# A change to a kernel

A Trainium2 kernel in raw Bass. Each change is traced through the code before it is run; then its result is given, and at the end why.

## The inputs

From the reference program:

~~~python
kernel_name = 'mk_audio_tower_d1_tok_audfeat512_r4_8c3b47'
~~~

The reference program's inputs, by name, type and shape:

~~~text
x: float32 [16, 64, 250]
L0_tok_conv_w: float32 [64, 1, 3]
L0_tok_conv_b: float32 [64]
L0_tok_lin_w: float32 [128, 64]
L0_tok_lin_b: float32 [128]
L0_tok_emb: float32 [64, 128]
L0_tok_ln_g: float32 [128]
L0_tok_ln_b: float32 [128]
L0_attn_kernel: float32 [3, 128, 128]
L0_ffn_W1: float32 [128, 128]
L0_ffn_b1: float32 [128]
L0_ffn_W2: float32 [128, 128]
L0_ffn_b2: float32 [128]
~~~

## The kernel

This version passes the check below.

~~~python
from contextlib import ExitStack
import concourse.bass as bass
from concourse import mybir
ALU = mybir.AluOpType
ACT = mybir.ActivationFunctionType
AX_X = mybir.AxisListType.X
F32 = mybir.dt.float32
BF16 = mybir.dt.bfloat16
EPS = 1e-5
SCORE_SCALE = 1.0 / 64 ** 0.5
def audio_tower(nc, x, tok_pack, weights, rows, out):
    NB, C, T = x.shape
    D = out.shape[2]
    H = T // 2
    NP = NB // 2
    DV = D + 1
    BIG = float(4 * T)
    x_pairs = x.rearrange("(k h) c t -> k (h c) t", h=2)
    out_pairs = out.rearrange("(j b) (a p) d -> j p (b a) d", b=2, p=H)
    with ExitStack() as ctx:
        def sb(name, shape, dt=F32):
            return ctx.enter_context(nc.sbuf_tensor(name, shape, dt))
        def sem(name):
            return ctx.enter_context(nc.semaphore(name))
        def bank(name):
            return ctx.enter_context(nc.psum_tensor(name, [128, 512], F32))
        bank_x = [bank("bank_x0"), bank("bank_x1")]
        bank_np, bank_v, bank_s0, bank_s1, bank_at, bank_o = (
            bank("bank_" + n) for n in ("np", "v", "s0", "s1", "at", "o"))
        x_ps = [t[0:H, 0:2 * D].rearrange("p (a d) -> p a d", a=2) for t in bank_x]
        n1t_ps = bank_np[:, 0:T]
        p_ps = bank_np[:, 0:T]
        v_ps = bank_v[0:H, 0:2 * D].rearrange("p (a d) -> p a d", a=2)
        s_ps = [t[0:H, 0:2 * T].rearrange("p (a t) -> p a t", a=2) for t in (bank_s0, bank_s1)]
        at_ps = bank_at[0:H, 0:2 * T].rearrange("p (c s) -> p c s", c=2)
        o_ps = bank_o[0:H, 0:2 * (D + 2)].rearrange("p (a d) -> p a d", a=2)
        sums_ps = bank_v[0:H, 0:T]
        t2_ps = [t[:, 0:2 * T] for t in bank_x]
        f1_ps = [bank_s0[:, 0:2 * T], bank_v[:, 0:2 * T]]
        y_ps = [t[0:H, :].rearrange("p (n d) -> p n d", d=D) for t in (bank_np, bank_at)]
        y_last_ps = bank_x[0][0:H, :].rearrange("p (n d) -> p n d", d=D)
        tok_w = sb("tok_w", [128, 2 * D + 4])
        lin_t = tok_w[:, 0:D]
        emb_b = tok_w[:, D + 4:2 * D + 4]
        conv_b = tok_w[:, D + 3:D + 4]
        lin_c = sb("lin_c", [128, D])
        lin_mean = sb("lin_mean", [128, 1])
        emb_mean = sb("emb_mean", [128, 1])
        emb_c = sb("emb_c", [128, D])
        mean_w = sb("mean_w", [128, H])
        cb_all = sb("cb_all", [H, D])
        cb_rest = sb("cb_rest", [C + 1, D])
        cb_rest2 = sb("cb_rest2", [C + 1, D])
        cb_hi = sb("cb_hi", [C + 1, D], BF16)
        cb_mid = sb("cb_mid", [C + 1, D], BF16)
        cb_rows = sb("cb_rows", [C + 1, D], BF16)
        warm = sb("warm", [128, 64], BF16)
        ones_b = sb("ones_b", [C + 1, H], BF16)
        w_sb = sb("w_sb", [128, 5 * D + 1])
        wq_t, wk_t, w_v, w1_t, w2_t = (w_sb[:, n * D:(n + 1) * D] for n in range(5))
        b1_col = w_sb[:, 5 * D:5 * D + 1]
        qk_w = sb("qk_w", [128, D])
        rows_sb = sb("rows_sb", [H, 3 * D])
        gamma = rows_sb[:, 0:D]
        beta_4, b2_4 = (rows_sb[:, n * D:(n + 1) * D].unsqueeze(1).broadcast_to((H, 4, D)) for n in (1, 2))
        ones_f = sb("ones_f", [H, H])
        ident = sb("ident", [128, 128])
        neg_half = sb("neg_half", [H, 4])
        eps = sb("eps", [H, 4])
        neg_one = sb("neg_one", [H, 4])
        one = sb("one", [H, 4])
        token_row = sb("token_row", [H, T])
        token_col = sb("token_col", [H, 2])
        x_head = sb("x_head", [128, 4, T + 2])
        x_slot = sb("x_slot", [128, T + 2])
        tap0 = sb("tap0", [128, T])
        tap01 = sb("tap01", [128, T])
        xc = sb("xc", [128, T])
        x_first = [sb(f"x_first{p}", [H, 2, D]) for p in range(2)]
        squared = sb("squared", [H, 4, D])
        var_x = sb("var_x", [H, 4])
        var_x_eps = sb("var_x_eps", [H, 4])
        rstd_x = sb("rstd_x", [H, 4])
        scaled = sb("scaled", [H, 4, D])
        h_all = sb("h_all", [H, NB, 2 * D])
        h_pairs = h_all[:, :, :].rearrange("p (k b) d -> p k (b d)", b=2)
        h_tiles = h_all[:, :, :].rearrange("p (k b) (a d) -> p k (b a) d", b=2, a=2)
        hb_all = sb("hb_all", [H, NP, 4, D])
        bn1 = sb("bn1", [H, 4, 6])
        mv1 = sb("mv1", [H, 4, 2])
        var1_eps = sb("var1_eps", [H, 4])
        neg_mean1 = sb("neg_mean1", [H, 4])
        rstd1 = sb("rstd1", [H, 4])
        shift1 = sb("shift1", [H, 4])
        n1 = [sb(f"n1_{p}", [H, 2, D]) for p in range(2)]
        n1t = [sb(f"n1t{p}", [128, T]) for p in range(2)]
        pt = [sb(f"pt{p}", [128, T]) for p in range(2)]
        v_sb = [sb(f"v{p}", [H, 2, DV]) for p in range(2)]
        neg_max = [sb(f"neg_max{p}", [H, 2]) for p in range(2)]
        a_sb = [sb(f"a{p}", [H, 2, T]) for p in range(2)]
        at_sb = [sb(f"at{p}", [H, 2, T]) for p in range(2)]
        row_sum = sb("row_sum", [H, 2])
        sum_diag = sb("sum_diag", [H, T])
        least = sb("least", [H, 1])
        cand0 = sb("cand0", [H, T])
        cand = sb("cand", [H, T])
        c0 = sb("c0", [H, 1])
        keep = sb("keep", [H, 2])
        rinv = sb("rinv", [H, 2])
        rinv_keep = sb("rinv_keep", [H, 2])
        bn2 = sb("bn2", [H, 4, 6])
        mv2 = sb("mv2", [H, 4, 2])
        var2_eps = sb("var2_eps", [H, 4])
        mean2 = sb("mean2", [H, NP, 4])
        rstd2 = sb("rstd2", [H, NP, 4])
        n2 = [sb(f"n2_{p}", [H, 4, D]) for p in range(2)]
        n2t = [sb(f"n2t{p}", [128, 2 * T]) for p in range(2)]
        g_sb = [sb(f"g{p}", [128, 2 * T]) for p in range(2)]
        landed_head = [sem(f"landed_x{k}") for k in range(4)]
        landed_x, landed_tok, landed_w, landed_rows, out_done = (
            sem(n) for n in ("landed_x", "landed_tok", "landed_w", "landed_rows", "out_done"))
        pads_zeroed, roots_consts, ident_zeroed, ident_ready, ones_ready, v_ones, iota_ready, tri_ready = (
            sem(n) for n in ("pads_zeroed", "roots_consts", "ident_zeroed", "ident_ready", "ones_ready",
                             "v_ones", "iota_ready", "tri_ready"))
        mean_w_ready, lin_centred, emb_centred, cb_mm, cb_ready, setup_step, qk_mm, qk_ready = (
            sem(n) for n in ("mean_w_ready", "lin_centred", "emb_centred", "cb_mm", "cb_ready", "setup_step",
                             "qk_mm", "qk_ready"))
        means_step, warm_ready, cb_all_ready, x_first_ready = (
            sem(n) for n in ("means_step", "warm_ready", "cb_all_ready", "x_first_ready"))
        tap0_ready, tap01_ready, conv_ready = (
            sem(n) for n in ("tap0_ready", "tap01_ready", "conv_ready"))
        xvar_ready, xvar_eps_ready, rstd_x_ready, x_scaled, h_ready = (
            sem(n) for n in ("xvar_ready", "xvar_eps_ready",
                             "rstd_x_ready", "x_scaled", "h_ready"))
        bn1_ready, stats1, eps1_ready, negm1_ready, rstd1_ready, shift1_ready, hb_ready = (
            sem(n) for n in ("bn1_ready", "stats1", "eps1_ready", "negm1_ready", "rstd1_ready",
                             "shift1_ready", "hb_ready"))
        stats2, eps2_ready, mean2_ready, rstd2_ready = (
            sem(n) for n in ("stats2", "eps2_ready", "mean2_ready", "rstd2_ready"))
        n2_ready, t2_mm, n2t_ready, f1_mm, gelu_ready, y_mm, y_ready = (
            sem(n) for n in ("n2_ready", "t2_mm", "n2t_ready", "f1_mm", "gelu_ready", "y_mm", "y_ready"))
        x_mm, n1_ready, n1t_mm, n1t_ready, p_mm, p_ready, v_mm, v_ready = (
            sem(n) for n in ("x_mm", "n1_ready", "n1t_mm", "n1t_ready", "p_mm", "p_ready", "v_mm", "v_ready"))
        s_mm, max_ready, exp_ready, at_mm, at_ready, o_mm, rinv_ready, keep_applied, resid_ready, bn2_ready = (
            sem(n) for n in ("s_mm", "max_ready", "exp_ready", "at_mm", "at_ready", "o_mm", "rinv_ready",
                             "keep_applied", "resid_ready", "bn2_ready"))
        sums_diagonal, sums_spread, sums_used, keep_ready = (
            sem(n) for n in ("sums_diagonal", "sums_spread", "sums_used", "keep_ready"))
        def after(value, first):
            return not isinstance(value, int) or value >= first
        block = ctx.enter_context(nc.Block())
        @block.sync
        def _(sp):
            sp.dma_start(x_head[:, 0, 1:T + 1], x_pairs[0]).then_inc(landed_head[0], 16)
            sp.dma_start(x_head[:, 1, 1:T + 1], x_pairs[1]).then_inc(landed_head[1], 16)
            sp.dma_start(w_sb[:, :], weights).then_inc(landed_w, 16)
            sp.dma_start(x_head[:, 2, 1:T + 1], x_pairs[2]).then_inc(landed_head[2], 16)
            sp.dma_start(x_head[:, 3, 1:T + 1], x_pairs[3]).then_inc(landed_head[3], 16)
            sp.dma_start(x_slot[:, 1:T + 1], x_pairs[4]).then_inc(landed_x, 16)
            with sp.Fori(5, NP) as k:
                sp.wait_ge(conv_ready, k)
                sp.dma_start(x_slot[:, 1:T + 1], x_pairs[k]).then_inc(landed_x, 16)
            with sp.Fori(0, NP - 1) as j:
                sp.wait_ge(y_ready, 2 * j + 2)
                sp.dma_start(out_pairs[j], hb_all[:, j, :, :]).then_inc(out_done, 16)
            for b in (NB - 2, NB - 1):
                sp.wait_ge(y_ready, b + 1)
                tiles = slice(2 * (b % 2), 2 * (b % 2) + 2)
                sp.dma_start(out_pairs[NP - 1][:, tiles, :], hb_all[:, NP - 1, tiles, :]).then_inc(out_done, 16)
            sp.wait_ge(out_done, 16 * (NP + 1))
        @block.gpsimd
        def _(pool):
            def first_tap(src):
                pool.tensor_scalar(tap0[:, :], src[:, 0:T], tok_w[:, D:D + 1], conv_b,
                                   ALU.mult, ALU.add).then_inc(tap0_ready, 1)
            def root_x(pair, par=0, m=2):
                tiles, done = slice(2 * par, 2 * par + 2 * m), 2 * pair + par + m
                pool.wait_ge(xvar_ready, 2 * done)
                pool.tensor_tensor(var_x_eps[:, tiles], var_x[:, tiles], eps[:, tiles], ALU.add)\
                    .then_inc(xvar_eps_ready, m)
                pool.wait_ge(xvar_eps_ready, done)
                pool.tensor_tensor(rstd_x[:, tiles], var_x_eps[:, tiles], neg_half[:, tiles], ALU.pow)\
                    .then_inc(rstd_x_ready, m)
            def root_1(pair, par=0, m=2):
                tiles, done = slice(2 * par, 2 * par + 2 * m), 2 * pair + par + m
                pool.wait_ge(stats1, done)
                pool.tensor_tensor(var1_eps[:, tiles], mv1[:, tiles, 1], eps[:, tiles], ALU.add).then_inc(eps1_ready, m)
                if after(pair, 1):
                    pool.tensor_tensor(neg_mean1[:, tiles], mv1[:, tiles, 0], neg_one[:, tiles], ALU.mult)\
                        .then_inc(negm1_ready, m)
                pool.wait_ge(eps1_ready, done)
                if after(done, 3):
                    pool.wait_ge(n1_ready, done - 2)
                pool.tensor_tensor(rstd1[:, tiles], var1_eps[:, tiles], neg_half[:, tiles], ALU.pow)\
                    .then_inc(rstd1_ready, m)
                if after(pair, 1):
                    pool.wait_ge(negm1_ready, done - 2)
                    pool.wait_ge(rstd1_ready, done)
                    pool.tensor_tensor(shift1[:, tiles], neg_mean1[:, tiles], rstd1[:, tiles], ALU.mult)\
                        .then_inc(shift1_ready, m)
            def root_2(k):
                pool.wait_ge(stats2, k + 1)
                pool.tensor_tensor(var2_eps[:, :], mv2[:, :, 1], eps[:, :], ALU.add).then_inc(eps2_ready, 1)
                pool.tensor_tensor(mean2[:, k, :], mv2[:, :, 0], one[:, :], ALU.mult).then_inc(mean2_ready, 1)
                pool.wait_ge(eps2_ready, k + 1)
                pool.tensor_tensor(rstd2[:, k, :], var2_eps[:, :], neg_half[:, :], ALU.pow).then_inc(rstd2_ready, 1)
            def add_beta(k):
                pool.wait_ge(x_scaled, 2 * k + 2)
                pool.tensor_tensor(h_tiles[:, k, :, :], scaled[:, :, :], beta_4, ALU.add).then_inc(h_ready, 2)
            def add_b2(k):
                pool.wait_ge(resid_ready, 2 * k + 2)
                pool.tensor_tensor(hb_all[:, k, :, :], h_tiles[:, k, :, :], b2_4, ALU.add).then_inc(hb_ready, 1)
            pool.memset(x_head[:, :, 0:1], 0.0).then_inc(pads_zeroed, 1)
            pool.memset(x_head[:, :, T + 1:T + 2], 0.0).then_inc(pads_zeroed, 1)
            pool.memset(x_slot[:, 0:1], 0.0).then_inc(pads_zeroed, 1)
            pool.memset(x_slot[:, T + 1:T + 2], 0.0).then_inc(pads_zeroed, 1)
            pool.memset(neg_half[:, :], -0.5).then_inc(roots_consts, 1)
            pool.memset(eps[:, :], EPS).then_inc(roots_consts, 1)
            pool.memset(neg_one[:, :], -1.0).then_inc(roots_consts, 1)
            pool.memset(one[:, :], 1.0).then_inc(roots_consts, 1)
            pool.memset(ident[:, :], 0.0).then_inc(ident_zeroed, 1)
            for p in range(2):
                pool.memset(v_sb[p][:, :, D:DV], 1.0).then_inc(v_ones, 1)
            pool.wait_ge(ident_zeroed, 1)
            pool.affine_select(out=ident[:, :], in_=ident[:, :], compare_op=ALU.not_equal, fill=1.0,
                               base=0, pattern=[[-1, 128]], channel_multiplier=1).then_inc(ident_ready, 1)
            pool.wait_ge(pads_zeroed, 4)
            pool.wait_ge(landed_tok, 16)
            pool.wait_ge(landed_head[0], 16)
            first_tap(x_head[:, 0, :])
            pool.iota(token_row[:, :], pattern=[[1, T]], base=0, channel_multiplier=0,
                      allow_small_or_imprecise_dtypes=True).then_inc(iota_ready, 1)
            pool.iota(token_col[:, :], pattern=[[H, 2]], base=0, channel_multiplier=1,
                      allow_small_or_imprecise_dtypes=True).then_inc(iota_ready, 1)
            pool.wait_ge(tap01_ready, 1)
            pool.wait_ge(landed_head[1], 16)
            first_tap(x_head[:, 1, :])
            pool.wait_ge(roots_consts, 4)
            root_x(0, 0, 1)
            root_x(0, 1, 1)
            root_1(0, 0, 1)
            root_x(1, 0, 1)
            root_1(0, 1, 1)
            pool.wait_ge(tap01_ready, 2)
            pool.wait_ge(landed_head[2], 16)
            first_tap(x_head[:, 2, :])
            root_x(1, 1, 1)
            root_1(1, 0, 1)
            pool.wait_ge(landed_head[3], 16)
            pool.wait_ge(tap01_ready, 3)
            first_tap(x_head[:, 3, :])
            root_1(1, 1, 1)
            root_x(2)
            pool.wait_ge(landed_rows, 16)
            add_beta(2)
            pool.wait_ge(landed_x, 16)
            pool.wait_ge(tap01_ready, 4)
            first_tap(x_slot)
            pool.wait_ge(landed_w, 16)
            for w in (w1_t, w2_t):
                pool.affine_select(out=w, in_=w, compare_op=ALU.is_ge, fill=0.0, base=0,
                                   pattern=[[1, D]], channel_multiplier=-1).then_inc(tri_ready, 1)
            with pool.Fori(1, NP - 4) as k:
                root_1(k + 1)
                root_x(k + 2)
                pool.wait_ge(landed_x, 16 * k + 16)
                pool.wait_ge(tap01_ready, k + 4)
                add_beta(k + 2)
                first_tap(x_slot)
                root_2(k - 1)
            for k in range(NP - 4, NP - 2):
                root_1(k + 1)
                root_x(k + 2)
                add_beta(k + 2)
                root_2(k - 1)
            root_1(NP - 1)
            root_2(NP - 3)
            add_b2(0)
            add_b2(1)
            root_2(NP - 2)
            add_b2(2)
            root_2(NP - 1)
            with pool.Fori(3, NP) as k:
                add_b2(k)
        @block.tensor
        def _(pe):
            def turn_n1(b, par):
                pe.wait_ge(n1_ready, b + 1)
                for a in range(2):
                    last = nc.tensor.transpose(n1t_ps[:, a * H:(a + 1) * H], n1[par][:, a, :], ident[0:H, 0:H])
                last.then_inc(n1t_mm, 1)
            def queries(b, par):
                pe.wait_ge(n1t_ready, b + 1)
                nc.tensor.matmul(p_ps, qk_w[:, :], n1t[par][:, :], start=True, stop=True).then_inc(p_mm, 1)
            def values(b, par):
                for a in range(2):
                    last = nc.tensor.matmul(v_ps[:, a, :], n1t[par][:, a * H:(a + 1) * H], w_v,
                                            start=True, stop=True)
                last.then_inc(v_mm, 1)
            def scores(b, par):
                pe.wait_ge(p_ready, b + 1)
                for a in range(2):
                    last = nc.tensor.matmul(s_ps[par][:, a, :], pt[par][:, a * H:(a + 1) * H], n1t[par][:, :],
                                            start=True, stop=True)
                last.then_inc(s_mm, 1)
            def turn_a(b, par):
                pe.wait_ge(exp_ready, b + 1)
                for a in range(2):
                    for c in range(2):
                        last = nc.tensor.transpose(at_ps[:, c, a * H:(a + 1) * H],
                                                   a_sb[par][:, a, c * H:(c + 1) * H], ident[0:H, 0:H])
                last.then_inc(at_mm, 1)
            def attend(b, par):
                pe.wait_ge(at_ready, b + 1)
                if after(b, 1):
                    pe.wait_ge(resid_ready, b)
                for a in range(2):
                    for c in range(2):
                        last = nc.tensor.matmul(o_ps[:, a, 0:DV], at_sb[par][:, c, a * H:(a + 1) * H],
                                                v_sb[par][:, c, :], start=(c == 0), stop=(c == 1))
                last.then_inc(o_mm, 1)
            def project(pair):
                pe.wait_ge(conv_ready, pair + 1)
                for a in range(2):
                    for par in range(2):
                        half = slice(par * C, (par + 1) * C)
                        nc.tensor.matmul(x_ps[par][:, a, :], xc[half, a * H:(a + 1) * H], lin_c[half, :],
                                         start=True, stop=False)
                    for par in range(2):
                        last = nc.tensor.matmul(x_ps[par][:, a, :], ones_b[:, 0:H], cb_rows[:, :],
                                                start=False, stop=True)
                        if a == 1:
                            last.then_inc(x_mm, 1)
            def keep_warm(count):
                for _ in range(count):
                    nc.tensor.matmul(bank_o[0:64, :], warm[:, :], warm[:, :].unsqueeze(1).broadcast_to((128, 8, 64)),
                                     start=True, stop=True)
            pe.wait_ge(warm_ready, 1)
            keep_warm(9)
            pe.wait_ge(ones_ready, 2)
            pe.wait_ge(mean_w_ready, 2)
            pe.wait_ge(emb_centred, 1)
            nc.tensor.matmul(bank_s0[0:H, 0:D], mean_w[:, :], emb_c[:, :], start=True, stop=True)\
                .then_inc(cb_mm, 1)
            keep_warm(1)
            pe.wait_ge(lin_centred, 1)
            pe.wait_ge(conv_ready, 1)
            for par in range(2):
                half = slice(par * C, (par + 1) * C)
                for a in range(2):
                    last = nc.tensor.matmul(x_ps[par][:, a, :], xc[half, a * H:(a + 1) * H], lin_c[half, :],
                                            start=True, stop=True)
                last.then_inc(x_mm, 1)
            pe.wait_ge(landed_w, 16)
            nc.tensor.matmul(bank_v[:, 0:D], wq_t, wk_t, start=True, stop=True).then_inc(qk_mm, 1)
            keep_warm(5)
            pe.wait_ge(cb_ready, 3)
            pe.wait_ge(x_first_ready, 2)
            project(1)
            keep_warm(9)
            pe.wait_ge(ident_ready, 1)
            turn_n1(0, 0)
            pe.wait_ge(qk_ready, 1)
            queries(0, 0)
            values(0, 0)
            scores(0, 0)
            turn_n1(1, 1)
            queries(1, 1)
            values(1, 1)
            pe.wait_ge(x_scaled, 4)
            project(2)
            turn_a(0, 0)
            scores(1, 1)
            turn_n1(2, 0)
            pe.wait_ge(v_ready, 2)
            pe.wait_ge(sums_diagonal, 1)
            nc.tensor.matmul(sums_ps, ones_f[:, :], sum_diag[:, :], start=True, stop=True).then_inc(sums_spread, 1)
            pe.wait_ge(v_ones, 2)
            attend(0, 0)
            pe.wait_ge(sums_used, 1)
            with pe.Fori(1, NP - 2) as k:
                queries(2 * k, 0)
                values(2 * k, 0)
                pe.wait_ge(x_scaled, 2 * k + 4)
                project(k + 2)
                turn_a(2 * k - 1, 1)
                scores(2 * k, 0)
                turn_n1(2 * k + 1, 1)
                attend(2 * k - 1, 1)
                queries(2 * k + 1, 1)
                values(2 * k + 1, 1)
                turn_a(2 * k, 0)
                scores(2 * k + 1, 1)
                turn_n1(2 * k + 2, 0)
                attend(2 * k, 0)
            for b in range(NB - 4, NB - 1):
                queries(b, b % 2)
                values(b, b % 2)
                turn_a(b - 1, 1 - b % 2)
                scores(b, b % 2)
                turn_n1(b + 1, 1 - b % 2)
                attend(b - 1, 1 - b % 2)
            def turn_n2(j, par):
                pe.wait_ge(n2_ready, j + 1)
                if after(j, 2):
                    pe.wait_ge(n2t_ready, j - 1)
                for n in range(4):
                    last = nc.tensor.transpose(t2_ps[par][:, n * H:(n + 1) * H], n2[par][:, n, :], ident[0:H, 0:H])
                last.then_inc(t2_mm, 1)
            def up(j, par):
                pe.wait_ge(n2t_ready, j + 1)
                if after(j, 2):
                    pe.wait_ge(gelu_ready, j - 1)
                nc.tensor.matmul(f1_ps[par], w1_t, n2t[par][:, :], start=True, stop=True).then_inc(f1_mm, 1)
            def down(j, par, banks=None):
                pe.wait_ge(gelu_ready, j + 1)
                if after(j, 2):
                    pe.wait_ge(y_ready, 2 * j - 2)
                for n in range(4):
                    bank = banks[n // 2] if banks else y_ps[par]
                    last = nc.tensor.matmul(bank[:, n, :], g_sb[par][:, n * H:(n + 1) * H], w2_t,
                                            start=True, stop=True)
                    if n % 2:
                        last.then_inc(y_mm, 1)
            queries(NB - 1, 1)
            values(NB - 1, 1)
            turn_n2(0, 0)
            turn_a(NB - 2, 0)
            scores(NB - 1, 1)
            turn_n2(1, 1)
            attend(NB - 2, 0)
            pe.wait_ge(tri_ready, 2)
            up(0, 0)
            turn_a(NB - 1, 1)
            up(1, 1)
            attend(NB - 1, 1)
            turn_n2(2, 0)
            down(0, 0)
            turn_n2(3, 1)
            up(2, 0)
            down(1, 1)
            with pe.Fori(1, NP // 2 - 1) as m:
                turn_n2(2 * m + 2, 0)
                up(2 * m + 1, 1)
                down(2 * m, 0)
                turn_n2(2 * m + 3, 1)
                up(2 * m + 2, 0)
                down(2 * m + 1, 1)
            up(NP - 1, 1)
            down(NP - 2, 0)
            down(NP - 1, 1, (y_ps[1], y_last_ps))
        @block.scalar
        def _(act):
            act.dma_start(tok_w[:, :], tok_pack).then_inc(landed_tok, 16)
            act.dma_start(rows_sb[:, :], rows.broadcast_to((H, 3 * D))).then_inc(landed_rows, 16)
            def squares(n, src=x_ps):
                nc.scalar.activation(squared[:, n, :], src[n // 2][:, n % 2, :], ACT.Square, scale=float(D) ** -0.5,
                                     accum_out=var_x[:, n:n + 1]).then_inc(xvar_ready, 1)
            def normalize_1(pair, par):
                act.wait_ge(shift1_ready, 2 * pair - 1 + par)
                for a in range(2):
                    n = 2 * par + a
                    last = nc.scalar.activation(n1[par][:, a, :], h_pairs[:, pair, n * D:(n + 1) * D], ACT.Identity,
                                                bias=shift1[:, n:n + 1], scale=rstd1[:, n:n + 1])
                last.then_inc(n1_ready, 1)
            def out_n1t(b, par):
                act.wait_ge(n1t_mm, b + 1)
                nc.scalar.activation(n1t[par][:, :], n1t_ps, ACT.Copy).then_inc(n1t_ready, 1)
            def out_p(b, par):
                act.wait_ge(p_mm, b + 1)
                nc.scalar.activation(pt[par][:, :], p_ps, ACT.Copy).then_inc(p_ready, 1)
            def out_v(b, par):
                act.wait_ge(v_mm, b + 1)
                nc.scalar.activation(v_sb[par][:, :, 0:D], v_ps, ACT.Copy).then_inc(v_ready, 1)
            def exps(b, par):
                act.wait_ge(max_ready, b + 1)
                for a in range(2):
                    last = nc.scalar.activation(a_sb[par][:, a, :], s_ps[par][:, a, :], ACT.Exp,
                                                bias=neg_max[par][:, a:a + 1])
                last.then_inc(exp_ready, 1)
            def out_at(b, par):
                act.wait_ge(at_mm, b + 1)
                nc.scalar.activation(at_sb[par][:, :, :], at_ps, ACT.Copy).then_inc(at_ready, 1)
            def step(k, xs=True):
                normalize_1(k, 1)
                out_p(2 * k, 0)
                out_v(2 * k, 0)
                if xs:
                    act.wait_ge(x_mm, 2 * k + 6)
                    squares(0)
                    squares(1)
                out_at(2 * k - 1, 1)
                if xs:
                    squares(2)
                    squares(3)
                out_n1t(2 * k + 1, 1)
                exps(2 * k, 0)
                out_p(2 * k + 1, 1)
                normalize_1(k + 1, 0)
                out_at(2 * k, 0)
                out_v(2 * k + 1, 1)
                out_n1t(2 * k + 2, 0)
                exps(2 * k + 1, 1)
            def head_squares(b, par):
                act.wait_ge(x_mm, b + 1)
                act.wait_ge(xvar_eps_ready, b - 1)
                squares(2 * par)
                squares(2 * par + 1)
            for n in range(4):
                act.wait_ge(x_first_ready, n // 2 + 1)
                squares(n, x_first)
            act.wait_ge(qk_mm, 1)
            nc.scalar.activation(qk_w[:, :], bank_v[:, 0:D], ACT.Copy, scale=SCORE_SCALE).then_inc(qk_ready, 1)
            head_squares(2, 0)
            head_squares(3, 1)
            out_n1t(0, 0)
            out_p(0, 0)
            out_v(0, 0)
            out_n1t(1, 1)
            out_p(1, 1)
            exps(0, 0)
            out_v(1, 1)
            normalize_1(1, 0)
            act.wait_ge(x_mm, 6)
            squares(0)
            squares(1)
            out_at(0, 0)
            squares(2)
            squares(3)
            out_n1t(2, 0)
            exps(1, 1)
            with act.Fori(1, NP - 2) as k:
                step(k)
            step(NP - 2, xs=False)
            def out_n2t(j, par):
                act.wait_ge(t2_mm, j + 1)
                if after(j, 2):
                    act.wait_ge(f1_mm, j - 1)
                nc.scalar.activation(n2t[par][:, :], t2_ps[par], ACT.Copy).then_inc(n2t_ready, 1)
            def gelu(j, par):
                act.wait_ge(f1_mm, j + 1)
                nc.scalar.activation(g_sb[par][:, :], f1_ps[par], ACT.Gelu, bias=b1_col).then_inc(gelu_ready, 1)
            normalize_1(NP - 1, 1)
            out_p(NB - 2, 0)
            out_v(NB - 2, 0)
            out_at(NB - 3, 1)
            out_n1t(NB - 1, 1)
            exps(NB - 2, 0)
            out_p(NB - 1, 1)
            out_v(NB - 1, 1)
            out_n2t(0, 0)
            out_at(NB - 2, 0)
            out_n2t(1, 1)
            exps(NB - 1, 1)
            out_at(NB - 1, 1)
            gelu(0, 0)
            with act.Fori(1, NP // 2) as m:
                for par in (1, 0):
                    out_n2t(2 * m + 1 - par, 1 - par)
                    gelu(2 * m - par, par)
            gelu(NP - 1, 1)
        @block.vector
        def _(dve):
            steps = [0]
            def chain(ins):
                steps[0] += 1
                ins.then_inc(setup_step, 1)
                dve.wait_ge(setup_step, steps[0])
            def second_tap(k, src):
                if isinstance(k, int) and k >= 1:
                    dve.wait_ge(conv_ready, k)
                dve.wait_ge(tap0_ready, k + 1)
                nc.vector.scalar_tensor_tensor(tap01[:, :], src[:, 1:T + 1], tok_w[:, D + 1:D + 2], tap0[:, :],
                                               ALU.mult, ALU.add).then_inc(tap01_ready, 1)
            def third_tap(k, src):
                dve.wait_ge(tap01_ready, k + 1)
                if after(k, 1):
                    dve.wait_ge(x_mm, 2 * k)
                nc.vector.scalar_tensor_tensor(xc[:, :], src[:, 2:T + 2], tok_w[:, D + 2:D + 3], tap01[:, :],
                                               ALU.mult, ALU.add).then_inc(conv_ready, 1)
            def scale_x(pair, par=0, m=2, src=x_ps):
                done = 2 * pair + par + m
                dve.wait_ge(rstd_x_ready, done)
                for n in range(2 * par, 2 * par + 2 * m):
                    last = nc.vector.scalar_tensor_tensor(scaled[:, n, :], src[n // 2][:, n % 2, :], rstd_x[:, n:n + 1],
                                                          gamma, ALU.mult, ALU.mult)
                last.then_inc(x_scaled, m)
            def stats_1(pair, par=0, m=2):
                dve.wait_ge(h_ready, 2 * pair + par + m)
                for n in range(2 * par, 2 * par + 2 * m):
                    last = nc.vector.bn_stats(bn1[:, n, :], h_pairs[:, pair, n * D:(n + 1) * D])
                last.then_inc(bn1_ready, m)
            def aggregate_1(par=0, m=2):
                for n in range(2 * par, 2 * par + 2 * m):
                    last = nc.vector.bn_aggr(mv1[:, n, :], bn1[:, n, :])
                last.then_inc(stats1, m)
            def head_h(pair, par, src):
                scale_x(pair, par, 1, src)
                dve.wait_ge(x_scaled, 2 * pair + par + 1)
                nc.vector.tensor_tensor(h_tiles[:, pair, 2 * par:2 * par + 2, :], scaled[:, 2 * par:2 * par + 2, :],
                                        beta_4[:, 0:2, :], ALU.add).then_inc(h_ready, 1)
            def head_stats(pair, par):
                b = 2 * pair + par
                stats_1(pair, par, 1)
                dve.wait_ge(bn1_ready, b + 1)
                if b >= 2:
                    dve.wait_ge(rstd1_ready, b - 1)
                    dve.wait_ge(n1_ready, b - 1)
                aggregate_1(par, 1)
            def head_n1(par):
                dve.wait_ge(rstd1_ready, par + 1)
                for n in (2 * par, 2 * par + 1):
                    last = nc.vector.tensor_scalar(n1[par][:, n % 2, :], h_tiles[:, 0, n, :], mv1[:, n, 0:1],
                                                   rstd1[:, n:n + 1], ALU.subtract, ALU.mult)
                last.then_inc(n1_ready, 1)
            def row_max(b, par):
                dve.wait_ge(s_mm, b + 1)
                nc.vector.tensor_reduce(neg_max[par][:, :], s_ps[par], AX_X, ALU.max, negate=True).then_inc(max_ready, 1)
            def residual(b):
                dve.wait_ge(o_mm, b + 1)
                nc.vector.reciprocal(rinv[:, :], o_ps[:, :, D]).then_inc(rinv_ready, 1)
                dve.wait_ge(rinv_ready, b + 1)
                nc.vector.tensor_tensor(rinv_keep[:, :], rinv[:, :], keep[:, :], ALU.mult).then_inc(keep_applied, 1)
                dve.wait_ge(keep_applied, b + 1)
                for a in range(2):
                    h = h_all[:, b, a * D:(a + 1) * D]
                    last = nc.vector.scalar_tensor_tensor(h, o_ps[:, a, 0:D], rinv_keep[:, a:a + 1], h,
                                                          ALU.mult, ALU.add)
                last.then_inc(resid_ready, 1)
            def stats_2(k, par):
                dve.wait_ge(resid_ready, 2 * k + 1 + par)
                for n in (2 * par, 2 * par + 1):
                    last = nc.vector.bn_stats(bn2[:, n, :], h_pairs[:, k, n * D:(n + 1) * D])
                last.then_inc(bn2_ready, 1)
            def aggregate_2():
                for n in range(4):
                    last = nc.vector.bn_aggr(mv2[:, n, :], bn2[:, n, :])
                last.then_inc(stats2, 1)
            nc.vector.memset(warm[:, :], 1.0).then_inc(warm_ready, 1)
            nc.vector.memset(mean_w[0:C, :], 1.0 / C).then_inc(mean_w_ready, 1)
            nc.vector.memset(mean_w[C:, :], 1.0).then_inc(mean_w_ready, 1)
            nc.vector.memset(ones_b[:, :], 1.0).then_inc(ones_ready, 1)
            nc.vector.memset(ones_f[:, :], 1.0).then_inc(ones_ready, 1)
            chain(nc.vector.memset(cb_rows[:, :], 0.0))
            dve.wait_ge(landed_tok, 16)
            nc.vector.tensor_reduce(lin_mean[:, :], lin_t, AX_X, ALU.add).then_inc(means_step, 1)
            nc.vector.tensor_reduce(emb_mean[:, :], emb_b, AX_X, ALU.add).then_inc(means_step, 1)
            dve.wait_ge(means_step, 2)
            nc.vector.tensor_scalar(lin_mean[:, :], lin_mean[:, :], 1.0 / D, None, ALU.mult).then_inc(means_step, 1)
            nc.vector.tensor_scalar(emb_mean[:, :], emb_mean[:, :], 1.0 / D, None, ALU.mult).then_inc(means_step, 1)
            dve.wait_ge(means_step, 4)
            nc.vector.tensor_scalar(emb_c[:, :], emb_b, emb_mean[:, :], None, ALU.subtract)\
                .then_inc(emb_centred, 1)
            second_tap(0, x_head[:, 0, :])
            nc.vector.tensor_scalar(lin_c[:, :], lin_t, lin_mean[:, :], None, ALU.subtract).then_inc(lin_centred, 1)
            third_tap(0, x_head[:, 0, :])
            dve.wait_ge(cb_mm, 1)
            cb_ps = bank_s0[0:C + 1, 0:D]
            nc.vector.tensor_copy(cb_all[:, :], bank_s0[0:H, 0:D]).then_inc(cb_all_ready, 1)
            chain(nc.vector.tensor_copy(cb_hi[:, :], cb_ps))
            chain(nc.vector.tensor_tensor(cb_rest[:, :], cb_ps, cb_hi[:, :], ALU.subtract))
            dve.wait_ge(cb_all_ready, 1)
            for par in range(2):
                dve.wait_ge(x_mm, par + 1)
                nc.vector.tensor_tensor(x_first[par][:, :, :], x_ps[par], cb_all[:, :].unsqueeze(1).broadcast_to((H, 2, D)),
                                        ALU.add).then_inc(x_first_ready, 1)
            chain(nc.vector.tensor_copy(cb_mid[:, :], cb_rest[:, :]))
            chain(nc.vector.tensor_tensor(cb_rest2[:, :], cb_rest[:, :], cb_mid[:, :], ALU.subtract))
            nc.vector.tensor_copy(cb_rows[0:1, :], cb_hi[0:1, :]).then_inc(cb_ready, 1)
            nc.vector.tensor_copy(cb_rows[32:33, :], cb_mid[32:33, :]).then_inc(cb_ready, 1)
            nc.vector.tensor_copy(cb_rows[64:65, :], cb_rest2[64:65, :]).then_inc(cb_ready, 1)
            second_tap(1, x_head[:, 1, :])
            third_tap(1, x_head[:, 1, :])
            dve.wait_ge(landed_rows, 16)
            head_h(0, 0, x_first)
            head_stats(0, 0)
            head_h(0, 1, x_first)
            head_n1(0)
            head_stats(0, 1)
            head_h(1, 0, x_ps)
            head_n1(1)
            head_stats(1, 0)
            second_tap(2, x_head[:, 2, :])
            row_max(0, 0)
            third_tap(2, x_head[:, 2, :])
            head_h(1, 1, x_ps)
            head_stats(1, 1)
            second_tap(3, x_head[:, 3, :])
            dve.wait_ge(exp_ready, 1)
            chain(nc.vector.tensor_reduce(row_sum[:, :], s_ps[0], AX_X, ALU.add))
            for a in range(2):
                last = nc.vector.tensor_scalar(sum_diag[:, a * H:(a + 1) * H], ident[0:H, 0:H], row_sum[:, a:a + 1],
                                               None, ALU.mult)
            last.then_inc(sums_diagonal, 1)
            row_max(1, 1)
            dve.wait_ge(sums_spread, 1)
            chain(nc.vector.tensor_reduce(least[:, :], sums_ps, AX_X, ALU.min))
            nc.vector.tensor_scalar(cand0[:, :], sums_ps, least[:, :], BIG, ALU.is_gt, ALU.mult).then_inc(sums_used, 1)
            third_tap(3, x_head[:, 3, :])
            scale_x(2)
            dve.wait_ge(sums_used, 1)
            dve.wait_ge(iota_ready, 2)
            chain(nc.vector.tensor_tensor(cand[:, :], cand0[:, :], token_row[:, :], ALU.add))
            chain(nc.vector.tensor_reduce(c0[:, :], cand[:, :], AX_X, ALU.min))
            nc.vector.tensor_scalar(keep[:, :], token_col[:, :], c0[:, :], None, ALU.not_equal).then_inc(keep_ready, 1)
            def from_scores(k):
                stats_2(k - 1, 0)
                residual(2 * k - 1)
                stats_2(k - 1, 1)
                scale_x(k + 2)
                dve.wait_ge(bn2_ready, 2 * k)
                row_max(2 * k + 1, 1)
                aggregate_2()
            dve.wait_ge(keep_ready, 1)
            residual(0)
            stats_1(2)
            dve.wait_ge(bn1_ready, 6)
            dve.wait_ge(shift1_ready, 2)
            aggregate_1()
            row_max(2, 0)
            second_tap(4, x_slot)
            third_tap(4, x_slot)
            from_scores(1)
            with dve.Fori(2, NP - 3) as k:
                residual(2 * k - 2)
                stats_1(k + 1)
                dve.wait_ge(bn1_ready, 2 * k + 4)
                second_tap(k + 3, x_slot)
                aggregate_1()
                third_tap(k + 3, x_slot)
                row_max(2 * k, 0)
                from_scores(k)
            def finish(j, y, first=0, m=2):
                tiles = slice(2 * first, 2 * first + 2 * m)
                dve.wait_ge(hb_ready, j + 1)
                dve.wait_ge(y_mm, 2 * j + first + m)
                nc.vector.tensor_tensor(hb_all[:, j, tiles, :], y[:, tiles, :], hb_all[:, j, tiles, :],
                                        ALU.add).then_inc(y_ready, m)
            def normalize_2(j, par):
                dve.wait_ge(mean2_ready, j + 1)
                dve.wait_ge(rstd2_ready, j + 1)
                if after(j, 2):
                    dve.wait_ge(t2_mm, j - 1)
                for n in range(4):
                    last = nc.vector.tensor_scalar(n2[par][:, n, :], h_pairs[:, j, n * D:(n + 1) * D],
                                                   mean2[:, j, n:n + 1], rstd2[:, j, n:n + 1],
                                                   ALU.subtract, ALU.mult)
                last.then_inc(n2_ready, 1)
            for k in range(NP - 3, NP):
                residual(2 * k - 2)
                if k < NP - 1:
                    stats_1(k + 1)
                    dve.wait_ge(bn1_ready, 2 * k + 4)
                    aggregate_1()
                else:
                    normalize_2(1, 1)
                row_max(2 * k, 0)
                stats_2(k - 1, 0)
                residual(2 * k - 1)
                if k < NP - 2:
                    scale_x(k + 2)
                elif k < NP - 1:
                    normalize_2(0, 0)
                row_max(2 * k + 1, 1)
                stats_2(k - 1, 1)
                dve.wait_ge(bn2_ready, 2 * k)
                dve.wait_ge(rstd2_ready, k - 1)
                aggregate_2()
            residual(NB - 2)
            stats_2(NP - 1, 0)
            normalize_2(2, 0)
            normalize_2(3, 1)
            residual(NB - 1)
            stats_2(NP - 1, 1)
            dve.wait_ge(bn2_ready, NB)
            dve.wait_ge(rstd2_ready, NP - 1)
            aggregate_2()
            for j in range(4, NP):
                normalize_2(j, j % 2)
                finish(j - 4, y_ps[j % 2])
            for j in range(NP - 4, NP - 1):
                finish(j, y_ps[j % 2])
            finish(NP - 1, y_ps[1], 0, 1)
            finish(NP - 1, y_last_ps, 1, 1)
def kernel(x, L0_tok_conv_w, L0_tok_conv_b, L0_tok_lin_w, L0_tok_lin_b, L0_tok_emb, L0_tok_ln_g, L0_tok_ln_b,
           L0_attn_kernel, L0_ffn_W1, L0_ffn_b1, L0_ffn_W2, L0_ffn_b2):
    import numpy as np
    import concourse.bacc as bacc
    from concourse.bass_utils import run_bass_kernel_spmd
    tok = np.concatenate([L0_tok_lin_w.T, L0_tok_conv_w[:, 0, :], L0_tok_conv_b[:, None]], axis=1)
    emb = np.concatenate([L0_tok_emb, L0_tok_lin_b[None, :],
                          np.zeros((2 * tok.shape[0] - L0_tok_emb.shape[0] - 1, L0_tok_emb.shape[1]), L0_tok_emb.dtype)])
    arrays = {
        "x_dram": np.ascontiguousarray(x),
        "tok_dram": np.ascontiguousarray(np.concatenate([np.concatenate([tok, tok], axis=0), emb], axis=1)),
        "weights_dram": np.ascontiguousarray(np.concatenate(
            [L0_attn_kernel[0].T, L0_attn_kernel[1].T, L0_attn_kernel[2], L0_ffn_W1.T, L0_ffn_W2.T,
             L0_ffn_b1[:, None]], axis=1)),
        "rows_dram": np.ascontiguousarray(np.concatenate([L0_tok_ln_g, L0_tok_ln_b, L0_ffn_b2])[None, :]),
    }
    nc = bacc.Bacc("TRN2", target_bir_lowering=False, num_devices=1)
    args = [nc.dram_tensor(n, a.shape, mybir.dt.from_np(a.dtype), kind="ExternalInput").ap()
            for n, a in arrays.items()]
    out_shape = (x.shape[0], x.shape[2], L0_tok_lin_w.shape[0])
    args.append(nc.dram_tensor("out_dram", out_shape, F32, kind="ExternalOutput").ap())
    audio_tower(nc, *args)
    r = run_bass_kernel_spmd(nc, [arrays], core_ids=[0])
    return r.results[0]["out_dram"]
~~~

## The check

Each version is built for the chip and then run in the instruction-level simulator with its race detector on. The run must end, and the outputs must be finite and agree with the reference within bounds. A version can fail by a data race, a semaphore race, a deadlock, NaN or inf, wrong values, a read of memory that it has not written, or a refusal by the build. The simulator fills memory that was never written with NaN and refuses most reads of bytes that still belong to an earlier tile. The race detector takes semaphore waits and drains, with what follows from them, as order. Queue order serves between TensorE's matmuls and transposes, except in the row-tile case below; on another engine it does not order a compute instruction's write after an earlier compute instruction's read, whatever the distance. It also counts as data races, when nothing orders them, two engines on one PSUM bank and 32-partition quadrant, reads included; two matmuls from different row tiles of one tiling mode into one bank and quadrant; and two Pool instructions in which different Q7 cores both read or both write the same 16 partitions, the cores being counted from each operand's start partition. A wait on an engine's compute instruction covers its earlier compute instructions. Most reads of SBUF or PSUM bytes last written under another tensor's name are refused, padding included.

## Change 1, to the kernel above

~~~diff
--- before.py
+++ after.py
@@ -14,7 +14,6 @@
     H = T // 2
     NP = NB // 2
     DV = D + 1
-    BIG = float(4 * T)
     x_pairs = x.rearrange("(k h) c t -> k (h c) t", h=2)
     out_pairs = out.rearrange("(j b) (a p) d -> j p (b a) d", b=2, p=H)
     with ExitStack() as ctx:
@@ -63,7 +62,6 @@
         rows_sb = sb("rows_sb", [H, 3 * D])
         gamma = rows_sb[:, 0:D]
         beta_4, b2_4 = (rows_sb[:, n * D:(n + 1) * D].unsqueeze(1).broadcast_to((H, 4, D)) for n in (1, 2))
-        ones_f = sb("ones_f", [H, H])
         ident = sb("ident", [128, 128])
         neg_half = sb("neg_half", [H, 4])
         eps = sb("eps", [H, 4])
@@ -99,10 +97,8 @@
         neg_max = [sb(f"neg_max{p}", [H, 2]) for p in range(2)]
         a_sb = [sb(f"a{p}", [H, 2, T]) for p in range(2)]
         at_sb = [sb(f"at{p}", [H, 2, T]) for p in range(2)]
-        row_sum = sb("row_sum", [H, 2])
-        sum_diag = sb("sum_diag", [H, T])
+        key_sum = sb("key_sum", [128, 1])
         least = sb("least", [H, 1])
-        cand0 = sb("cand0", [H, T])
         cand = sb("cand", [H, T])
         c0 = sb("c0", [H, 1])
         keep = sb("keep", [H, 2])
@@ -144,8 +140,8 @@
         s_mm, max_ready, exp_ready, at_mm, at_ready, o_mm, rinv_ready, keep_applied, resid_ready, bn2_ready = (
             sem(n) for n in ("s_mm", "max_ready", "exp_ready", "at_mm", "at_ready", "o_mm", "rinv_ready",
                              "keep_applied", "resid_ready", "bn2_ready"))
-        sums_diagonal, sums_spread, sums_used, keep_ready = (
-            sem(n) for n in ("sums_diagonal", "sums_spread", "sums_used", "keep_ready"))
+        sums_spread, sums_used, keep_ready = (
+            sem(n) for n in ("sums_spread", "sums_used", "keep_ready"))
         def after(value, first):
             return not isinstance(value, int) or value >= first
         block = ctx.enter_context(nc.Block())
@@ -228,9 +224,9 @@
             pool.wait_ge(landed_tok, 16)
             pool.wait_ge(landed_head[0], 16)
             first_tap(x_head[:, 0, :])
-            pool.iota(token_row[:, :], pattern=[[1, T]], base=0, channel_multiplier=0,
+            pool.iota(token_row[:, :], pattern=[[-1, T]], base=T, channel_multiplier=0,
                       allow_small_or_imprecise_dtypes=True).then_inc(iota_ready, 1)
-            pool.iota(token_col[:, :], pattern=[[H, 2]], base=0, channel_multiplier=1,
+            pool.iota(token_col[:, :], pattern=[[-H, 2]], base=T, channel_multiplier=-1,
                       allow_small_or_imprecise_dtypes=True).then_inc(iota_ready, 1)
             pool.wait_ge(tap01_ready, 1)
             pool.wait_ge(landed_head[1], 16)
@@ -337,7 +333,7 @@
                                      start=True, stop=True)
             pe.wait_ge(warm_ready, 1)
             keep_warm(9)
-            pe.wait_ge(ones_ready, 2)
+            pe.wait_ge(ones_ready, 1)
             pe.wait_ge(mean_w_ready, 2)
             pe.wait_ge(emb_centred, 1)
             nc.tensor.matmul(bank_s0[0:H, 0:D], mean_w[:, :], emb_c[:, :], start=True, stop=True)\
@@ -373,8 +369,8 @@
             scores(1, 1)
             turn_n1(2, 0)
             pe.wait_ge(v_ready, 2)
-            pe.wait_ge(sums_diagonal, 1)
-            nc.tensor.matmul(sums_ps, ones_f[:, :], sum_diag[:, :], start=True, stop=True).then_inc(sums_spread, 1)
+            pe.wait_ge(n1t_ready, 1)
+            nc.tensor.matmul(sums_ps, key_sum[:, :].broadcast_to((128, H)), pt[0][:, :], start=True, stop=True).then_inc(sums_spread, 1)
             pe.wait_ge(v_ones, 2)
             attend(0, 0)
             pe.wait_ge(sums_used, 1)
@@ -513,7 +509,8 @@
             nc.scalar.activation(qk_w[:, :], bank_v[:, 0:D], ACT.Copy, scale=SCORE_SCALE).then_inc(qk_ready, 1)
             head_squares(2, 0)
             head_squares(3, 1)
-            out_n1t(0, 0)
+            act.wait_ge(n1t_mm, 1)
+            nc.scalar.activation(n1t[0][:, :], n1t_ps, ACT.Identity, accum_out=key_sum[:, :]).then_inc(n1t_ready, 1)
             out_p(0, 0)
             out_v(0, 0)
             out_n1t(1, 1)
@@ -640,7 +637,6 @@
             nc.vector.memset(mean_w[0:C, :], 1.0 / C).then_inc(mean_w_ready, 1)
             nc.vector.memset(mean_w[C:, :], 1.0).then_inc(mean_w_ready, 1)
             nc.vector.memset(ones_b[:, :], 1.0).then_inc(ones_ready, 1)
-            nc.vector.memset(ones_f[:, :], 1.0).then_inc(ones_ready, 1)
             chain(nc.vector.memset(cb_rows[:, :], 0.0))
             dve.wait_ge(landed_tok, 16)
             nc.vector.tensor_reduce(lin_mean[:, :], lin_t, AX_X, ALU.add).then_inc(means_step, 1)
@@ -686,22 +682,16 @@
             head_h(1, 1, x_ps)
             head_stats(1, 1)
             second_tap(3, x_head[:, 3, :])
-            dve.wait_ge(exp_ready, 1)
-            chain(nc.vector.tensor_reduce(row_sum[:, :], s_ps[0], AX_X, ALU.add))
-            for a in range(2):
-                last = nc.vector.tensor_scalar(sum_diag[:, a * H:(a + 1) * H], ident[0:H, 0:H], row_sum[:, a:a + 1],
-                                               None, ALU.mult)
-            last.then_inc(sums_diagonal, 1)
             row_max(1, 1)
             dve.wait_ge(sums_spread, 1)
             chain(nc.vector.tensor_reduce(least[:, :], sums_ps, AX_X, ALU.min))
-            nc.vector.tensor_scalar(cand0[:, :], sums_ps, least[:, :], BIG, ALU.is_gt, ALU.mult).then_inc(sums_used, 1)
+            dve.wait_ge(iota_ready, 2)
+            nc.vector.scalar_tensor_tensor(cand[:, :], sums_ps, least[:, :], token_row[:, :],
+                                           ALU.is_le, ALU.mult).then_inc(sums_used, 1)
             third_tap(3, x_head[:, 3, :])
             scale_x(2)
             dve.wait_ge(sums_used, 1)
-            dve.wait_ge(iota_ready, 2)
-            chain(nc.vector.tensor_tensor(cand[:, :], cand0[:, :], token_row[:, :], ALU.add))
-            chain(nc.vector.tensor_reduce(c0[:, :], cand[:, :], AX_X, ALU.min))
+            chain(nc.vector.tensor_reduce(c0[:, :], cand[:, :], AX_X, ALU.max))
             nc.vector.tensor_scalar(keep[:, :], token_col[:, :], c0[:, :], None, ALU.not_equal).then_inc(keep_ready, 1)
             def from_scores(k):
                 stats_2(k - 1, 0)
~~~

### Trace

1. Hunks in order.
- `BIG` goes.
- `ones_f` goes.
- `row_sum`, `sum_diag` and `cand0` go, and `key_sum` [128, 1] arrives.
- Semaphore `sums_diagonal` goes.
- Both iotas count down from T.
- PE waits `ones_ready` for 1 instead of 2.
- The sums matmul takes a broadcast `key_sum` and `pt[0]`, still into bank_v, after `n1t_ready` 1.
- ACT copies n1t for batch 0 with Identity and `accum_out=key_sum`.
- The DVE memset of `ones_f` goes.
- DVE loses the `exp_ready` wait, `row_sum` and the diagonal. One `scalar_tensor_tensor` makes `cand`, the iota wait moves up, and the reduce becomes max.

2. Sizes. `x_pairs` fills 128 partitions with 2C, so C = 64. `y_ps` indexes four D-wide pieces of a 512-column bank, and D = 128 agrees with the 128-row `qk_w`. 2T ≤ 512 gives T ≤ 256; T = 256, H = 128 serve for the numbers. SBUF shrinks.

3. Is the new sum the same quantity? `scores` computes s[q, t] = sum over c of pt[c, q]·n1t[c, t]. The old sum over t is therefore sum over c of pt[c, q]·key_sum[c], with key_sum[c] = sum over t of n1t[c, t]. The matmul computes lhsT.T @ rhs. With lhsT[c, m] = key_sum[c] for every m and rhs = `pt[0]`, each row m of the [H, T] result holds all T sums. `SCORE_SCALE` is already in `qk_w`, so the scale is unchanged. Only fp32 summation order differs; it matters only if the two smallest sums are almost tied. The inputs' gap is not printed, so a small risk stays.

4. Is the selection the same? `token_row` = 256 − t, from 256 down to 1. `token_col[p, a]` = 256 − 128a − p. `cand` = (sums ≤ least)·(256 − t): zero except at the minimum, and at least 1 there. For a minimum at t = 0 the max is 256, matched by a = 0, p = 0; at t = 130 it is 126, matched by a = 1, p = 2; at t = 255 it is 1, matched by a = 1, p = 127. A tie takes the greatest 256 − t, the first t, as the old min did. `keep` is 0 there and 1 elsewhere. The numbers are exact in fp32.

5. Operand legality. Matmul: `key_sum` starts at partition 0, is fp32, and has dim 0 of 128 with a zero step in the free dim; `pt[0]` is [128, 256] and the output has 256 columns, within one bank. `rows.broadcast_to` already broadcasts a size-1 dim and `keep_warm` already streams a zero step as the moving operand. The Trainium skill's TensorE page, "TensorE: Matmul & The Clock Gate", limits fast weight load to non-FP32 input, so that mode's column-step limits do not apply. DVE: `sums_ps` is the only tensor input in PSUM; `least` is a pointer scalar in SBUF and `token_row` is in SBUF. That meets the one-PSUM-input rule of the PSUM page. The argument order matches `third_tap`. ACT: Identity with default bias and scale plus an accumulator resembles `squares`, which also leaves bias at its default.

6. Does `key_sum` hold old or unwritten data? Its one writer is the ACT instruction carrying `n1t_ready` +1. `squares` shows the form: the accumulator is overwritten on every use and one increment covers both outputs, since Pool reads `var_x` after `xvar_ready`. PE waits for `n1t_ready` 1. The instruction covers all T columns of `n1t_ps`, which two transposes wrote before `n1t_mm` 1. ACT still waits for that value. No later write to `key_sum` exists.

7. `pt[0]`: could it be unwritten or overwritten? `scores(0, 0)` on PE waited for `p_ready` 1 before the sums matmul. The next writer is `out_p(2, 0)`, which waits for `p_mm` 3. That comes from `queries(2, 0)`, after the sums matmul on PE; matmuls complete in program order, so the read is over.

8. bank_v. The write still follows `v_ready` 2, so ACT has read both v results; the `qk_w` read came earlier. DVE reads after `sums_spread` 1. Its reduce is chained, then the new instruction carries `sums_used`. PE's next write there, `values(2, 0)`, follows `sums_used` 1. ACT's next read needs `v_mm` 3. No collision appears.

9. What hung on the removed waits?
- DVE's `exp_ready` 1 kept its bank_s0 reduce away from ACT; that reduce is gone. DVE next reads bank_s0 in `row_max(2, 0)`, after `s_mm` 3. `scores(2, 0)` sits behind `turn_a(0, 0)`, which waited for `exp_ready` 1, and its own `p_ready` 3 is later on ACT than `exps(0, 0)`. Thus the rewrites of bank_s0 and `neg_max[0]` both follow the exp's reads.
- PE's `sums_diagonal` stood before the sums matmul and `attend(0, 0)`. The latter reads `at_sb[0]` and `v_sb[0]`, covered by `at_ready`, `v_ready` and `v_ones`, and writes bank_o, which earlier only PE wrote. Nothing else leaned on it.

10. Same-engine DVE neighbours. `least` is chained before its scalar read. `cand` is written once, and `sums_used` 1 precedes the max. `c0` is chained before `keep`. `scale_x(2)` rewrites `scaled` after `head_h(1, 1)` read it: `head_stats(1, 1)` waits for `h_ready` 4, past that read. `stats_1(2)` rewrites `bn1`: its `h_ready` 6 comes from Pool after `root_1(1, 1)`, which waited for `stats1` 4. `third_tap(3)` keeps `x_mm` 6. None used the deleted lines.

11. Semaphores. `ones_ready` is now incremented once, by `ones_b`, and its single wait is for 1. `setup_step` is counted in Python, so dropping one chain stays consistent. `sums_used` has one increment. Is `iota_ready` 2 now a cycle? Pool issues both iotas before waiting for `tap01_ready` 1, after inputs and `first_tap` only, so it arrives early.

12. Deadlock. DVE's `row_max(1, 1)` needs `s_mm` 2, hence `project(2)` with `conv_ready` 3 and `x_scaled` 4, both earlier on DVE, and `turn_a(0, 0)` with `exp_ready` 1, fed by `row_max(0, 0)`, also earlier. `sums_spread` needs `turn_n1(2, 0)`, from ACT's `normalize_1(1, 0)`, fed by Pool's `root_1(1, 0)`. It also needs `v_ready` 2. ACT issues both before it needs `max_ready` 2, so no cycle forms.

13. Leftovers: no printed line still names `BIG`, `ones_f`, `row_sum`, `sum_diag`, `cand0` or `sums_diagonal`.

14. Weighing. No fault was found. The riskiest new access is PE's read of `key_sum`, closed by `pe.wait_ge(n1t_ready, 1)` on the instruction that writes it. The remaining doubts are a near tie in the minimum and the builder's view of the zero-step stationary operand. The forecast is a pass.

Verdict before the run: it passes the check (chance of passing: 88 in 100).

### Result

The version passed the check. It also gave the right result on a Trainium2 chip.

## Why change 1 passed

A near version failed with a data race:

~~~text
RaceCondition: Single-core race (core 0)
WRITE(n1t0) without proper synchronization with prior op READ(n1t0) which is DVE instruction #62, but this WRITE is only synchronized with DVE instructions through #55.
Prior Instruction I-1050 : DVE TensorReduce out=[dt.float32@key_sum_set:[[1, 128], [1, 1]]] in=[dt.float32@n1t0_set:[[250, 128], [1, 250]]] op=AluOpType.add axis=AxisListType.X  update:S[key_sum_ready]++1
Current Instruction I-767 : ACT Activation wait:S[n1t_mm]>=3 out=[dt.float32@n1t0_set:[[250, 128], [1, 250]]] in=[dt.float32@bank_np_set:[[512, 128], [1, 250]], 0, 1, 0] func=ActivationFunctionType.Copy  update:S[n1t_ready]++1
~~~

From that version to this one:

~~~diff
--- before.py
+++ after.py
@@ -141,6 +141,6 @@
             sem(n) for n in ("s_mm", "max_ready", "exp_ready", "at_mm", "at_ready", "o_mm", "rinv_ready",
                              "keep_applied", "resid_ready", "bn2_ready"))
-        key_sum_ready, sums_spread, sums_used, keep_ready = (
-            sem(n) for n in ("key_sum_ready", "sums_spread", "sums_used", "keep_ready"))
+        sums_spread, sums_used, keep_ready = (
+            sem(n) for n in ("sums_spread", "sums_used", "keep_ready"))
         def after(value, first):
             return not isinstance(value, int) or value >= first
@@ -370,5 +370,5 @@
             turn_n1(2, 0)
             pe.wait_ge(v_ready, 2)
-            pe.wait_ge(key_sum_ready, 1)
+            pe.wait_ge(n1t_ready, 1)
             nc.tensor.matmul(sums_ps, key_sum[:, :].broadcast_to((128, H)), pt[0][:, :], start=True, stop=True).then_inc(sums_spread, 1)
             pe.wait_ge(v_ones, 2)
@@ -510,5 +510,6 @@
             head_squares(2, 0)
             head_squares(3, 1)
-            out_n1t(0, 0)
+            act.wait_ge(n1t_mm, 1)
+            nc.scalar.activation(n1t[0][:, :], n1t_ps, ACT.Identity, accum_out=key_sum[:, :]).then_inc(n1t_ready, 1)
             out_p(0, 0)
             out_v(0, 0)
@@ -682,5 +683,4 @@
             head_stats(1, 1)
             second_tap(3, x_head[:, 3, :])
-            nc.vector.tensor_reduce(key_sum[:, :], n1t[0][:, :], AX_X, ALU.add).then_inc(key_sum_ready, 1)
             row_max(1, 1)
             dve.wait_ge(sums_spread, 1)
~~~

The delicate place is the reuse of `n1t[0]` by `out_n1t(2, 0)`. In the near version DVE reduced `n1t[0]` into `key_sum` and signalled `key_sum_ready`. PE waited for that only after `turn_n1(2, 0)`, whose `n1t_mm` 3 is all that the blamed ACT write waits for. The message says the write was "only synchronized with DVE instructions through #55", while the read was #62.

Here the sum comes from `accum_out=key_sum[:, :]` on the ACT copy that produces `n1t[0]`, so DVE no longer reads that buffer. Its only readers are PE's `queries(0, 0)`, `values(0, 0)` and `scores(0, 0)`. All precede `turn_n1(2, 0)` on PE, so `n1t_mm` 3 covers them, by the check's rule that a wait on an engine's compute instruction covers its earlier compute instructions. The rule in the message and the check is that a write needs order after an earlier read on another engine.

`key_sum` is written once, and `pe.wait_ge(n1t_ready, 1)` orders PE's read. `pt[0]` is ready through `p_ready` 1 in `scores(0, 0)` and is rewritten only after `p_mm` 3. The algebra also holds: summing each query's row of s over the keys equals `key_sum` contracted with `pt[0]`, and the reversed iota with max keeps the first minimum.

The trace in hindsight. The forecast was right. Steps 3, 4, 6 and 7 decide it, though no step names the later rewrite of `n1t[0]`, the place where the near version broke.

Step 11 is false in "dropping one chain": two go, those of `row_sum` and of the `cand` addition. It is also false in "after inputs and `first_tap` only": Pool waits for `ident_zeroed` 1 and `pads_zeroed` 4 too, on its own memsets, so no cycle arises. Step 2's stand-in "T = 256, H = 128" is not the run's shape: the message prints 250 columns, so T = 250 and H = 125. Step 4's argument holds with those values, but its case t = 255 does not exist: the last token, t = 249, gives 1, matched by a = 1, p = 124. t = 0 gives 250, matched by a = 0, p = 0, and t = 130 gives 120, matched by a = 1, p = 5.

The passes settle the zero-step stationary operand and, for the tested inputs, the near-tie doubt.

To carry over. When a reduction over a double-buffered tile moves between engines, check that the buffer's next writer waits for the new reader; a consumer's wait placed after the signal that frees the buffer does not order it.
